# Doubling the gather ring of the summing layers and overlaying the staging buffers for edge types and pickers on layer tensors

A Trainium2 kernel in raw Bass, reviewed for correctness before it was run.

## The reference

~~~python
import numpy as np
import jax
import jax.numpy as jnp
def _softmax(x, axis=-1):
    return jax.nn.softmax(x, axis=axis)
def _gelu(x):
    return jax.nn.gelu(x, approximate=True)
def _silu(x):
    return jax.nn.silu(x)
def _sigmoid(x):
    return jax.nn.sigmoid(x)
def _layernorm(x, axis=-1, eps=1e-05):
    m = jnp.mean(x, axis=axis, keepdims=True)
    v = jnp.var(x, axis=axis, keepdims=True)
    return (x - m) / jnp.sqrt(v + eps)
def _scatter_add(tgt, idx, src, axis=0):
    return tgt.at[idx].add(src)
def _segment_sum(src, seg, n):
    return jax.ops.segment_sum(src, seg, n)
kernel_name = 'mk_gnn_resnorm_d4_gnn_r32_796942'
def setup_inputs(seed: int=0):
    np.random.seed(seed)
    _w = jnp.asarray
    def _rec_inputs():
        import jax
        import jax.numpy as jnp
        _gk = jax.random.key(seed)
        x = -0.0003713 + 1 * jax.random.normal(jax.random.fold_in(_gk, 1), (3125, 128), jnp.float32)
        _s = jax.random.randint(jax.random.fold_in(_gk, 2), (25000,), 0, 3125, jnp.int32)
        _d = jax.random.randint(jax.random.fold_in(_gk, 3), (25000,), 0, 3125, jnp.int32)
        _loop = jnp.arange(3125, dtype=jnp.int32)
        src = jnp.concatenate([_s, _d, _loop])
        dst = jnp.concatenate([_d, _s, _loop])
        _o = jnp.argsort(dst, stable=True)
        src = src[_o]
        dst = dst[_o]
        edge_type_16 = jax.random.randint(jax.random.fold_in(_gk, 13), (53125,), 0, 16, jnp.int32)
        edge_type_32 = jax.random.randint(jax.random.fold_in(_gk, 14), (53125,), 0, 32, jnp.int32)
        return (x, src, dst, edge_type_16, edge_type_32)
    x, src, dst, edge_type_16, edge_type_32 = _rec_inputs()
    def _L0_gnn_setup():
        import jax, jax.numpy as jnp
        import numpy as np
        N_NODES = 3125
        N_EDGES = 18750
        D_IN = 128
        D_OUT = 128
        N_REL = 16
        N_BASES = 2
        key = jax.random.key(seed)
        k1, k2, k3, k4, k5, k6 = jax.random.split(key, 6)
        x = jax.random.normal(k1, (N_NODES, D_IN), dtype=jnp.float32)
        edge_idx = jax.random.randint(k2, (2, N_EDGES), 0, N_NODES, dtype=jnp.int32)
        edge_type = jax.random.randint(k3, (N_EDGES,), 0, N_REL, dtype=jnp.int32)
        self_weight = jax.random.normal(k4, (D_IN, D_OUT), dtype=jnp.float32) * (2.0 / D_IN) ** 0.5
        bases = jax.random.normal(k5, (N_BASES, D_IN, D_OUT), dtype=jnp.float32) * (2.0 / (D_IN + D_OUT)) ** 0.5
        base_weights = jax.random.normal(k6, (N_REL, N_BASES), dtype=jnp.float32) * (2.0 / (N_REL + N_BASES)) ** 0.5
        return {'x': x, 'edge_idx': edge_idx, 'edge_type': edge_type, 'self_weight': self_weight, 'bases': bases, 'base_weights': base_weights}
    _L0_gnn_all = _L0_gnn_setup()
    _L0_gnn_in = {k: v for k, v in _L0_gnn_all.items() if k in ('self_weight', 'bases', 'base_weights')}
    del _L0_gnn_all
    def _L1_gnn_setup():
        import jax, jax.numpy as jnp
        import numpy as np
        N_NODES = 3125
        N_EDGES = 50000
        D = 128
        N_RELS = 32
        N_BASES = 4
        N_LAYERS = 2
        key = jax.random.key(seed)
        ks = jax.random.split(key, 8)
        feat = jax.random.normal(ks[0], (N_NODES, D), dtype=jnp.float32)
        src = jax.random.randint(ks[1], (N_EDGES,), 0, N_NODES, dtype=jnp.int32)
        dst = jax.random.randint(ks[2], (N_EDGES,), 0, N_NODES, dtype=jnp.int32)
        etype = jax.random.randint(ks[3], (N_EDGES,), 0, N_RELS, dtype=jnp.int32)
        scale = 1.0 / np.sqrt(D)
        basis = jax.random.normal(ks[4], (N_LAYERS, N_BASES, D, D), dtype=jnp.float32) * scale
        comp = jax.random.normal(ks[5], (N_LAYERS, N_RELS, N_BASES), dtype=jnp.float32)
        loop_w = jax.random.normal(ks[6], (N_LAYERS, D, D), dtype=jnp.float32) * scale
        bias = jnp.zeros((N_LAYERS, D), dtype=jnp.float32)
        return {'feat': feat, 'src': src, 'dst': dst, 'etype': etype, 'basis': basis, 'comp': comp, 'loop_w': loop_w, 'bias': bias}
    _L1_gnn_all = _L1_gnn_setup()
    _L1_gnn_in = {k: v for k, v in _L1_gnn_all.items() if k in ('basis', 'comp', 'loop_w', 'bias')}
    del _L1_gnn_all
    def _L2_gnn_setup():
        import jax, jax.numpy as jnp
        import numpy as np
        N_NODES = 3125
        N_EDGES = 20000
        IN_DIM = 128
        OUT_DIM = 128
        key = jax.random.key(seed)
        k1, k2, k3, k4 = jax.random.split(key, 4)
        x = jax.random.normal(k1, (N_NODES, IN_DIM), dtype=jnp.float32)
        edge_index = jax.random.randint(k2, (2, N_EDGES), 0, N_NODES, dtype=jnp.int64)
        bound = 1.0 / np.sqrt(IN_DIM)
        W = jax.random.uniform(k3, (OUT_DIM, IN_DIM), minval=-bound, maxval=bound, dtype=jnp.float32)
        b = jax.random.uniform(k4, (OUT_DIM,), minval=-bound, maxval=bound, dtype=jnp.float32)
        return {'x': x, 'edge_index': edge_index, 'W': W, 'b': b}
    _L2_gnn_all = _L2_gnn_setup()
    _L2_gnn_in = {k: v for k, v in _L2_gnn_all.items() if k in ('W', 'b')}
    del _L2_gnn_all
    def _L3_gnn_setup():
        import jax, jax.numpy as jnp
        import numpy as np
        N, E, IN_DIM, OUT_DIM, H = (50000, 25000, 128, 16, 8)
        key = jax.random.key(seed)
        ks = jax.random.split(key, 10)
        h = jax.random.normal(ks[0], (N, IN_DIM), dtype=jnp.float32)
        row = jnp.sort(jax.random.randint(ks[1], (E,), 0, N))
        col = jax.random.randint(ks[2], (E,), 0, N)
        s = 1.0 / np.sqrt(IN_DIM)
        Wq = jax.random.normal(ks[3], (IN_DIM, OUT_DIM * H), dtype=jnp.float32) * s
        Wk = jax.random.normal(ks[4], (IN_DIM, OUT_DIM * H), dtype=jnp.float32) * s
        Wv = jax.random.normal(ks[5], (IN_DIM, OUT_DIM * H), dtype=jnp.float32) * s
        bq = jnp.zeros((OUT_DIM * H,), jnp.float32)
        bk = jnp.zeros((OUT_DIM * H,), jnp.float32)
        bv = jnp.zeros((OUT_DIM * H,), jnp.float32)
        return {'h': h, 'Wq': Wq, 'bq': bq, 'Wk': Wk, 'bk': bk, 'Wv': Wv, 'bv': bv, 'row': row, 'col': col}
    _L3_gnn_all = _L3_gnn_setup()
    _L3_gnn_in = {k: v for k, v in _L3_gnn_all.items() if k in ('Wq', 'bq', 'Wk', 'bk', 'Wv', 'bv')}
    del _L3_gnn_all
    return {'x': x, 'src': src, 'dst': dst, 'edge_type_16': edge_type_16, 'edge_type_32': edge_type_32, 'L0_gnn_self_weight': _L0_gnn_in['self_weight'], 'L0_gnn_bases': _L0_gnn_in['bases'], 'L0_gnn_base_weights': _L0_gnn_in['base_weights'], 'L1_gnn_basis': _L1_gnn_in['basis'], 'L1_gnn_comp': _L1_gnn_in['comp'], 'L1_gnn_loop_w': _L1_gnn_in['loop_w'], 'L1_gnn_bias': _L1_gnn_in['bias'], 'L2_gnn_W': _L2_gnn_in['W'], 'L2_gnn_b': _L2_gnn_in['b'], 'L3_gnn_Wq': _L3_gnn_in['Wq'], 'L3_gnn_bq': _L3_gnn_in['bq'], 'L3_gnn_Wk': _L3_gnn_in['Wk'], 'L3_gnn_bk': _L3_gnn_in['bk'], 'L3_gnn_Wv': _L3_gnn_in['Wv'], 'L3_gnn_bv': _L3_gnn_in['bv']}
def reference(x, src, dst, edge_type_16, edge_type_32, L0_gnn_self_weight, L0_gnn_bases, L0_gnn_base_weights, L1_gnn_basis, L1_gnn_comp, L1_gnn_loop_w, L1_gnn_bias, L2_gnn_W, L2_gnn_b, L3_gnn_Wq, L3_gnn_bq, L3_gnn_Wk, L3_gnn_bk, L3_gnn_Wv, L3_gnn_bv):
    import jax
    import jax.numpy as jnp
    def _L0_gnn_ref(x, edge_idx, edge_type, self_weight, bases, base_weights):
        import jax, jax.numpy as jnp
        import numpy as np
        N_NODES = 3125
        N_EDGES = 18750
        D_IN = 128
        D_OUT = 128
        N_REL = 16
        N_BASES = 2
        heads = edge_idx[0]
        tails = edge_idx[1]
        gathered = x[heads]
        n_rel = base_weights.shape[0]
        def work_relation(acc, rel_inputs):
            rel, coef = rel_inputs
            rel_mask = (edge_type == rel)[:, None]
            msgs = jnp.where(rel_mask, gathered, 0.0)
            scattered = jnp.zeros_like(x).at[tails].add(msgs)
            w_rel = jnp.einsum('b,bio->io', coef, bases)
            return (acc + scattered @ w_rel, None)
        init = jnp.zeros((x.shape[0], bases.shape[2]), dtype=x.dtype)
        rel_out, _ = jax.lax.scan(work_relation, init, (jnp.arange(n_rel, dtype=edge_type.dtype), base_weights))
        return x @ self_weight + rel_out
    def _L1_gnn_ref(feat, src, dst, etype, basis, comp, loop_w, bias):
        import jax, jax.numpy as jnp
        import numpy as np
        N_NODES = 3125
        N_EDGES = 50000
        D = 128
        N_RELS = 32
        N_BASES = 4
        N_LAYERS = 2
        n_nodes = feat.shape[0]
        n_layers, n_bases = (basis.shape[0], basis.shape[1])
        h = feat
        for l in range(n_layers):
            h_src = h[src]
            c = comp[l][etype]
            msg = c[:, 0:1] * (h_src @ basis[l, 0])
            for b in range(1, n_bases):
                msg = msg + c[:, b:b + 1] * (h_src @ basis[l, b])
            agg = jax.ops.segment_sum(msg, dst, num_segments=n_nodes)
            h = jnp.tanh(agg + h @ loop_w[l] + bias[l])
        return h
    def _L2_gnn_ref(x, edge_index, W, b):
        import jax, jax.numpy as jnp
        import numpy as np
        N_NODES = 3125
        N_EDGES = 20000
        IN_DIM = 128
        OUT_DIM = 128
        src = edge_index[0]
        dst = edge_index[1]
        messages = x[src]
        agg = jax.ops.segment_sum(messages, dst, num_segments=x.shape[0])
        out = jax.nn.relu(agg @ W.T + b)
        return out
    def _L3_gnn_ref(h, Wq, bq, Wk, bk, Wv, bv, row, col):
        import jax, jax.numpy as jnp
        import numpy as np
        N, E, IN_DIM, OUT_DIM, H = (50000, 25000, 128, 16, 8)
        n = h.shape[0]
        scaling = OUT_DIM ** (-0.5)
        q = (h @ Wq + bq).reshape(n, OUT_DIM, H) * scaling
        k = (h @ Wk + bk).reshape(n, OUT_DIM, H)
        v = (h @ Wv + bv).reshape(n, OUT_DIM, H)
        s = jnp.einsum('edh,edh->eh', q[row], k[col])
        m = jax.ops.segment_max(s, row, num_segments=n)
        p = jnp.exp(s - m[row])
        z = jax.ops.segment_sum(p, row, num_segments=n)
        attn = p / z[row]
        out = jax.ops.segment_sum(attn[:, None, :] * v[col], row, num_segments=n)
        return out.reshape(n, -1)
    edge_index = jnp.stack([src, dst])
    x = _layernorm(x + _L0_gnn_ref(x, edge_index, edge_type_16, L0_gnn_self_weight, L0_gnn_bases, L0_gnn_base_weights), axis=-1)
    x = _layernorm(x + _L1_gnn_ref(x, src, dst, edge_type_32, L1_gnn_basis, L1_gnn_comp, L1_gnn_loop_w, L1_gnn_bias), axis=-1)
    x = _layernorm(x + _L2_gnn_ref(x, edge_index, L2_gnn_W, L2_gnn_b), axis=-1)
    x = _layernorm(x + _L3_gnn_ref(x, L3_gnn_Wq, L3_gnn_bq, L3_gnn_Wk, L3_gnn_bk, L3_gnn_Wv, L3_gnn_bv, src, dst), axis=-1)
    return x
_drawn_inputs = setup_inputs
def setup_inputs(seed=0):
    import zlib
    import numpy as np
    out = dict(_drawn_inputs(seed))
    spreads = {'L1_gnn_bias': (0.0, 0.1),
     'L3_gnn_bq': (0.0, 0.28),
     'L3_gnn_bk': (0.0, 0.8),
     'L3_gnn_bv': (0.0, 0.1)}
    factors = {}
    for name, (base, spread) in spreads.items():
        noise = np.random.default_rng([zlib.crc32(name.encode()), seed]).standard_normal(out[name].shape)
        drawn = base * np.exp(spread * noise) if base else spread * noise
        out[name] = jnp.asarray(drawn.astype(out[name].dtype))
    for name, factor in factors.items():
        out[name] = (out[name] * factor).astype(out[name].dtype)
    return out
~~~

## The kernel before

This version passed the check below.

Parts that the change does not touch are left out, as marked.

~~~python
import math
from contextlib import ExitStack
import concourse.bass as bass
from concourse import mybir
F32 = mybir.dt.float32
BF16 = mybir.dt.bfloat16
I32 = mybir.dt.int32
ALU = mybir.AluOpType
ACT = mybir.ActivationFunctionType
AX_X = mybir.AxisListType.X
P = 128
N = 3125
E = 53125
D = 128
NT = 25
NP = NT * P
EC = 416
EP = EC * P
R16, R32 = 16, 32
NCO = 10
HEADS, HD = 8, 16
GR = 2
NG = EC // GR
W = 24
BMAX = NP + 8
AGW = BMAX + W
GRING = 32
GP = GRING // GR
SRING = 4
PB = 4
CSTEP = 8
NSTEP = EC // CSTEP
LEAD = 12
LOADS = 32
def ready(t):
    share = min(1.0, P * (t + 1) / N)
    return min(NG, math.ceil((share * E + 5 * math.sqrt(E * share * (1 - share))) / (GR * P)) + 1)
READY = [ready(t) for t in range(NT)]
TILE_AT = {r: t for t, r in enumerate(READY)}
BLK = 32
RING = 32
GRP = 8
WRING = 4
SCAP = E + NT + BLK + 3 * RING
DEGS = 64
PAD_DST = 4095
HIST = 64
PIECE = 16
BIG = 3.0e38
LOW = -1.0e30
EPS = 1e-5
C_ID = 0
C_TRIL = C_ID + P
C_TRIU = C_TRIL + P
C_I64 = C_TRIU + P
C_D64 = C_I64 + HIST
C_I32 = C_D64 + DEGS
C_REL = C_I32 + BLK
C_EPS = C_REL + 1
C_ONE = C_EPS + 1
C_NODE = C_ONE + P
C_LIM = C_NODE + NT
C_W = C_LIM + NG
def constants():
    import numpy as np
    c = np.zeros((P, C_W), np.float32)
    r = np.arange(P)
    c[:, C_ID:C_ID + P] = np.eye(P)
    c[:, C_TRIL:C_TRIL + P] = r[:, None] < r[None, :]
    c[:, C_TRIU:C_TRIU + P] = r[:, None] > r[None, :]
    c[:, C_I64:C_I64 + HIST] = np.arange(HIST)
    c[:, C_D64:C_D64 + DEGS] = np.arange(DEGS)[::-1]
    c[:, C_I32:C_I32 + BLK] = np.arange(BLK)
    k = r % 64
    c[:, C_REL] = np.where(k < R16, k, np.where(k < R16 + R32, k - R16, -1))
    c[:, C_EPS] = EPS
    c[:, C_ONE:C_ONE + P] = 1.0
    c[:, C_NODE:C_NODE + NT] = r[:, None] * NT + np.arange(NT)[None, :]
    for t, g in enumerate(READY):
        if g < NG:
            c[:, C_LIM + g] = P * (t + 1)
    return c
def pickers():
    import numpy as np
    c = np.zeros((NSTEP, NSTEP // 4, P), np.float32)
    for j in range(NSTEP // 4):
        c[4 * j, j, 0:R16] = 1
        c[4 * j + 1, j, 64:64 + R16] = 1
        c[4 * j + 2, j, R16:R16 + R32] = 1
        c[4 * j + 3, j, 64 + R16:64 + R16 + R32] = 1
    return c.reshape(NSTEP, -1)
def bc(ap, axis, n):
    ap = ap.unsqueeze(axis)
    return ap.broadcast_to([*ap.shape[:axis], n, *ap.shape[axis + 1:]])
def program(nc, a, out):
    ctx = ExitStack()
    def sb(name, shape, dt=F32):
        return ctx.enter_context(nc.sbuf_tensor(name, shape, dt))
    def dram(name, shape, dt=F32):
        return nc.dram_tensor(name, shape, dt).ap()
    with ctx:
        d = {
            "hist": dram("hist_d", [2, HIST * HIST]),
            "node": dram("node_d", [NP, 4], I32),
            "stream": dram("stream_d", [P, SCAP], I32),
            "h": [a["x"]] + [dram(f"h{i}_d", [NP, D]) for i in range(1, 4)],
            "qx": dram("qx_d", [NP, 2 * D]),
            "kv": dram("kv_d", [NP, 2 * D]),
        }
        con = sb("con", [P, C_W])
        zrow = sb("zrow", [1, 512], BF16)
        dst_s = sb("dst_s", [P, EC], I32)
        with ExitStack() as mid:
            sum_layers(nc, mid, a, d, con, dst_s)
        node = sb("node", [P, NT, 4], I32)
        starts = sb("starts", [1, NT + 2], I32)
        with ExitStack() as mid:
            attention_prep(nc, mid, a, d, con, zrow, dst_s, node, starts)
        attention(nc, ctx, out, d, con, zrow, node, starts)
class Layer:
    def __init__(self, n, table, kind, nb, f0, weights, self_term, bias, x_in, x_res, x_out):
        self.n, self.table, self.kind, self.nb, self.f0 = n, table, kind, nb, f0
        self.weights, self.self_term, self.bias = weights, self_term, bias
        self.x_in, self.x_res, self.x_out = x_in, x_res, x_out
def sum_layers(nc, ctx, a, d, con, dst_s):
    def sb(name, shape, dt=F32):
        return ctx.enter_context(nc.sbuf_tensor(name, shape, dt))
    def psum(name, shape):
        return ctx.enter_context(nc.psum_tensor(name, shape, F32))
    def sem(name):
        return ctx.enter_context(nc.semaphore(name))
    ident = con[:, C_ID:C_ID + P]
    ones_row = con[0:1, C_ONE:C_ONE + P]
    iota = con[:, C_I64:C_I64 + W]
    w_self = sb("w_self", [P, D])
    w_bases = sb("w_bases", [P, 2, D])
    w_basis = sb("w_basis", [P, 2, 4, D])
    w_loop = sb("w_loop", [P, 2, D])
    w_lin = sb("w_lin", [P, D])
    w_qkv = sb("w_qkv", [P, 3 * D])
    b_rows = sb("b_rows", [1, 6 * D])
    wrel = sb("wrel", [P, 2 * NCO])
    wsplit = sb("wsplit", [P, 3, 2 * NCO], BF16)
    wrest = sb("wrest", [P, 2, 2 * NCO])
    idx = sb("idx", [P, EC], I32)
    base_b = sb("base_b", [P, NG], I32)
    last_r = sb("last_r", [1, NG], I32)
    span_r = sb("span_r", [1, 2, NG], I32)
    late_r = sb("late_r", [1, NG])
    npass_f = sb("npass_f", [1, 3])
    npass_i = sb("npass_i", [1, 1], I32)
    base_w = sb("base_w", [1, NG], I32)
    rel_0 = sb("rel_0", [P, EC])
    rel = sb("rel", [P, EC])
    typ = sb("typ", [NSTEP, 4, 512], I32)
    typ_b = sb("typ_b", [NSTEP, 4, 512], BF16)
    pick = sb("pick", [NSTEP, NSTEP // 4 * P])
    pick_b = sb("pick_b", [NSTEP, NSTEP // 4 * P], BF16)
    oht = sb("oht", [P, 2, 512], BF16)
    coef = sb("coef", [P, EC, NCO])
    XA = sb("XA", [P, NT, D])
    XB = sb("XB", [P, NT, D])
    H = sb("H", [P, NT, D])
    agg = sb("agg", [P, 4, AGW])
    G = sb("G", [P, GRING, D])
    S = sb("S", [P, SRING * GR, 4 * W])
    xt_s = sb("xt_s", [P, 2, D])
    y = sb("y", [P, 2, D])
    act_o = sb("act_o", [P, 2, D])
    bn6 = sb("bn6", [P, 2, 6])
    mv = sb("mv", [P, 2, 2])
    std = sb("std", [P, 2, 1])
    rstd = sb("rstd", [P, 2, 1])
    kv_s = sb("kv_s", [P, 3, 2 * D])
    p_g = psum("p_g", [P, PB, 512])
    p_xt = psum("p_xt", [P, 512])
    p_o = psum("p_o", [P, 512])
    p_a = psum("p_a", [P, 512])
    p_c = psum("p_c", [P, 512])
    s_idx, s_dst, s_typ, s_con, s_x, s_ww, s_b = (sem(f"s_{k}") for k in ("idx", "dst", "typ", "con", "x", "ww", "b"))
    s_prep, s_np, s_lay = sem("s_prep"), sem("s_np"), sem("s_lay")
    s_end, s_go = sem("s_end"), sem("s_go")
    s_arr = [sem(f"s_arr{k}") for k in range(GP)]
    s_pass = sem("s_pass")
    s_S, s_mm, s_added = sem("s_S"), sem("s_mm"), sem("s_added")
    s_pick, s_eq, s_cmm, s_cf = sem("s_pick"), sem("s_eq"), sem("s_cmm"), sem("s_cf")
    s_xtr, s_xtc, s_o, s_tanh = sem("s_xtr"), sem("s_xtc"), sem("s_o"), sem("s_tanh")
    s_y, s_bs, s_ba, s_std, s_rs, s_done = (sem(f"s_{k}") for k in ("y", "bs", "ba", "std", "rs", "done"))
    s_qkv, s_kv, s_st = sem("s_qkv"), sem("s_kv"), sem("s_st")
    s_kvst = [sem(f"s_kvst{k}") for k in range(3)]
    per_pass = range(s_pass.num, s_kvst[2].num + 1)
    L = [
        Layer(0, d["h"][0], "res", 2, 0, [w_bases[:, b, :] for b in range(2)], w_self[:], None, XA, XA, XB),
        Layer(1, d["h"][1], "tanh", 4, 2, [w_basis[:, 0, b, :] for b in range(4)], w_loop[:, 0, :], b_rows[:, 0:D],
              XB, None, H),
        Layer(2, d["h"][2], "tanh_res", 4, 6, [w_basis[:, 1, b, :] for b in range(4)], w_loop[:, 1, :],
              b_rows[:, D:2 * D], H, XB, XA),
        Layer(3, d["h"][3], "relu_res", 1, None, [w_lin[:]], None, b_rows[:, 2 * D:3 * D], None, XA, XB),
    ]
    END = NG + 16
    def tile_at(i):
        return TILE_AT.get(i)
    def step_at(i):
        return i // 4 if i % 4 == 0 and 0 <= i // 4 < NSTEP else None
    def passes(eng, npass, turn, body):
        with eng.Fori(0, npass):
            body()
            eng.reg_add(turn, turn, 1)
            eng.sem_inc(s_end, 1)
            eng.wait_ge(s_go, eng.snap(turn, min_val=1, max_val=1000))
            eng.nop(nofuse=True)
    block = nc.Block()
    with block:
        @block.sync
        def _(sp):
            sp.dma_start(idx[:], a["src"]).then_inc(s_idx, 16)
            sp.dma_start(dst_s[:], a["dst"]).then_inc(s_dst, 16)
            sp.dma_start(base_b[:], a["base"].partition_broadcast(P)).then_inc(s_dst, 16)
            sp.dma_start(last_r[:], a["last"]).then_inc(s_dst, 16)
            sp.dma_start(typ[:], a["typ"]).then_inc(s_typ, 16)
            sp.dma_start(pick[:], a["pick"]).then_inc(s_typ, 16)
            sp.dma_start(wrel[:], a["wrel"]).then_inc(s_typ, 16)
            sp.dma_start(XA[:], a["x"].rearrange("(t p) d -> p t d", p=P)).then_inc(s_x, 16)
            turn = sp.alloc_register("turn_sp")
            sp.reg_mov(turn, 0)
            sp.wait_ge(s_np, 7)
            npass = sp.value_load(npass_i[0:1, 0:1], min_val=1, max_val=200)
            for l in L:
                def body(l=l):
                    if l.kind == "relu_res":
                        for t in range(NT):
                            rows = slice(t * P, (t + 1) * P)
                            sp.wait_ge(s_kv, t + 1)
                            sp.dma_start(d["kv"][rows, :], kv_s[:, t % 3, :]).then_inc(s_kvst[t % 3], 16)
                            sp.dma_start(d["qx"][rows, 0:D], H[:, t, :]).then_inc(s_st, 16)
                            sp.dma_start(d["qx"][rows, D:2 * D], l.x_out[:, t, :]).then_inc(s_st, 16)
                        sp.wait_ge(s_st, 16 * 2 * NT)
                        for k in range(3):
                            sp.wait_ge(s_kvst[k], 16 * len(range(k, NT, 3)))
                    else:
                        for t in range(NT):
                            sp.wait_ge(s_done, t + 1)
                            sp.dma_start(d["h"][l.n + 1][t * P:(t + 1) * P, :], l.x_out[:, t, :]).then_inc(s_st, 16)
                        sp.wait_ge(s_st, 16 * NT)
                passes(sp, npass, turn, body)
        @block.gpsimd
        def _(pool):
            turn = pool.alloc_register("turn_pool")
            pool.reg_mov(turn, 0)
            pool.wait_ge(s_np, 7)
            npass = pool.value_load(npass_i[0:1, 0:1], min_val=1, max_val=200)
            pool.wait_ge(s_idx, 16)
            for l in L:
                def body(l=l):
                    for c in range(EC):
                        g = c // GR
                        if g >= GP and c % (4 * GR) == 0:
                            pool.wait_ge(s_mm, g - GP + 4)
                        pool.indirect_dma_start(G[:, c % GRING, :], None, l.table,
                                                bass.IndirectOffsetOnAxis(ap=idx[:, c:c + 1], axis=0)
                                                ).then_inc(s_arr[g % GP], 16)
                passes(pool, npass, turn, body)
        @block.tensor
        def _(pe):
            turn = pe.alloc_register("turn_pe")
            pe.reg_mov(turn, 0)
            pe.wait_ge(s_con, 16)
            pe.wait_ge(s_ww, 16 * 7)
            pe.wait_ge(s_x, 16)
            pe.wait_ge(s_np, 7)
            npass = pe.value_load(npass_i[0:1, 0:1], min_val=1, max_val=200)
            pe.wait_ge(s_prep, 6)
            def coef_pick(s):
                if s > 0:
                    pe.wait_ge(s_eq, s)
                pe.matmul(p_a[:], pick_b[:, s // 4 * P:(s // 4 + 1) * P], typ_b[:, s % 4, :], start=True,
                          stop=True).then_inc(s_pick, 1)
            def coef_sum(s):
                pe.wait_ge(s_eq, s + 1)
                if s > 0:
                    pe.wait_ge(s_cf, s)
                for j in range(4):
                    for k in range(3):
                        last = pe.matmul(p_c[:, j * 2 * NCO:(j + 1) * 2 * NCO], oht[:, s % 2, j * P:(j + 1) * P],
                                         wsplit[:, k, :], start=(k == 0), stop=(k == 2))
                last.then_inc(s_cmm, 1)
            def sums(l, g, landed):
                width = l.nb * W
                pe.wait_ge(s_S, g + 1)
                if g >= PB:
                    pe.wait_ge(s_added, g - PB + 1)
                pe.wait_ge(s_arr[g % GP], landed + 16 * GR * (g // GP + 1))
                for k in range(GR):
                    c = g * GR + k
                    last = pe.matmul(p_g[:, g % PB, 0:width], G[:, c % GRING, :], S[:, c % (SRING * GR), 0:width],
                                     start=(k == 0), stop=(k == GR - 1))
                last.then_inc(s_mm, 1)
            def transposed(l, t):
                if t > 0:
                    pe.wait_ge(s_xtc, t)
                pe.transpose(p_xt[:, 0:D], l.x_in[:, t, :], ident).then_inc(s_xtr, 1)
            def product(l, t):
                pe.wait_ge(s_added, READY[t])
                if l.self_term is not None:
                    pe.wait_ge(s_xtc, t + 1)
                if t > 0:
                    pe.wait_ge({"res": s_y, "relu_res": s_y, "tanh": s_done, "tanh_res": s_tanh}[l.kind], t)
                rows = slice(t * P, (t + 1) * P)
                for b in range(l.nb):
                    last = pe.matmul(p_o[:, 0:D], agg[:, b, rows], l.weights[b], start=(b == 0),
                                     stop=(b == l.nb - 1 and l.self_term is None and l.bias is None))
                if l.self_term is not None:
                    last = pe.matmul(p_o[:, 0:D], xt_s[:, t % 2, :], l.self_term, start=False, stop=(l.bias is None))
                if l.bias is not None:
                    last = pe.matmul(p_o[:, 0:D], ones_row, l.bias, start=False, stop=True)
                last.then_inc(s_o, 1)
            def x3_transposed(l, t):
                pe.wait_ge(s_done, t + 1)
                if t > 0:
                    pe.wait_ge(s_xtc, t)
                pe.transpose(p_xt[:, 0:D], l.x_out[:, t, :], ident).then_inc(s_xtr, 1)
            def qkv(l, t):
                pe.wait_ge(s_xtc, t + 1)
                if t > 0:
                    pe.wait_ge(s_kv, t)
                pe.matmul(p_a[:, 0:3 * D], xt_s[:, t % 2, :], w_qkv[:], start=True, stop=False)
                pe.matmul(p_a[:, 0:3 * D], ones_row, b_rows[:, 3 * D:6 * D], start=False, stop=True).then_inc(s_qkv, 1)
            for l in L:
                def body(l=l):
                    landed = pe.snap(turn, min_val=0, max_val=1000) * (16 * EC // GP)
                    for i in range(-LEAD, END):
                        if l.n == 0:
                            if (s := step_at(i + 12)) is not None:
                                coef_pick(s)
                            if (s := step_at(i + 8)) is not None:
                                coef_sum(s)
                        if 0 <= i < NG:
                            sums(l, i, landed)
                        if l.self_term is not None and (t := tile_at(i + 2)) is not None:
                            transposed(l, t)
                        if (t := tile_at(i - 3)) is not None:
                            product(l, t)
                        if l.kind == "relu_res":
                            if (t := tile_at(i - 10)) is not None:
                                x3_transposed(l, t)
                            if (t := tile_at(i - 12)) is not None:
                                qkv(l, t)
                passes(pe, npass, turn, body)
        @block.scalar
        def _(act):
            act.dma_start(con[:], a["con"]).then_inc(s_con, 16)
            for w, name in ((w_self, "w_self"), (w_bases, "w_bases"), (w_basis, "w_basis"), (w_loop, "w_loop"),
                            (w_lin, "w_lin"), (w_qkv, "w_qkv"), (b_rows, "b_rows")):
                act.dma_start(w[:], a[name]).then_inc(s_ww, 16)
            turn = act.alloc_register("turn_act")
            act.reg_mov(turn, 0)
            act.wait_ge(s_con, 16)
            act.wait_ge(s_np, 7)
            npass = act.value_load(npass_i[0:1, 0:1], min_val=1, max_val=200)
            def coef_out(s):
                act.wait_ge(s_cmm, s + 1)
                act.activation(coef[:, s * CSTEP:(s + 1) * CSTEP, :].rearrange("p c f -> p (c f)"),
                               p_c[:, 0:CSTEP * NCO], ACT.Copy).then_inc(s_cf, 1)
            def copy_transposed(l, t):
                act.wait_ge(s_xtr, t + 1)
                if t >= 2:
                    act.wait_ge(s_qkv if l.kind == "relu_res" else s_o, t - 1)
                act.activation(xt_s[:, t % 2, :], p_xt[:, 0:D], ACT.Copy).then_inc(s_xtc, 1)
            def tanh(l, t):
                act.wait_ge(s_o, t + 1)
                if l.kind == "tanh":
                    act.activation(l.x_out[:, t, :], p_o[:, 0:D], ACT.Tanh).then_inc(s_done, 1)
                else:
                    if t >= 2:
                        act.wait_ge(s_y, t - 1)
                    act.activation(act_o[:, t % 2, :], p_o[:, 0:D], ACT.Tanh).then_inc(s_tanh, 1)
            def deviation(l, t):
                act.wait_ge(s_ba, t + 1)
                if t >= 2:
                    act.wait_ge(s_rs, t - 1)
                act.activation(std[:, t % 2, :], mv[:, t % 2, 1:2], ACT.Sqrt, bias=con[:, C_EPS:C_EPS + 1],
                               scale=1.0).then_inc(s_std, 1)
            def qkv_out(l, t):
                act.wait_ge(s_qkv, t + 1)
                if t >= 3:
                    act.wait_ge(s_kvst[t % 3], 16 * (t // 3))
                act.activation(H[:, t, :], p_a[:, 0:D], ACT.Copy, scale=float(HD) ** -0.5)
                act.activation(kv_s[:, t % 3, :], p_a[:, D:3 * D], ACT.Copy).then_inc(s_kv, 1)
            for l in L:
                def body(l=l):
                    for i in range(-LEAD, END):
                        if l.n == 0 and (s := step_at(i + 6)) is not None:
                            coef_out(s)
                        if l.self_term is not None and (t := tile_at(i + 1)) is not None:
                            copy_transposed(l, t)
                        if l.kind in ("tanh", "tanh_res") and (t := tile_at(i - 4)) is not None:
                            tanh(l, t)
                        if l.kind != "tanh" and (t := tile_at(i - 8)) is not None:
                            deviation(l, t)
                        if l.kind == "relu_res":
                            if (t := tile_at(i - 11)) is not None:
                                copy_transposed(l, t)
                            if (t := tile_at(i - 13)) is not None:
                                qkv_out(l, t)
                passes(act, npass, turn, body)
        @block.vector
        def _(dve):
            dve.wait_ge(s_dst, 48)
            dve.tensor_tensor(rel_0[:].rearrange("p (g k) -> p g k", k=GR), dst_s[:].rearrange("p (g k) -> p g k", k=GR),
                              bc(base_b[:], 2, GR), ALU.subtract).then_inc(s_prep, 1)
            dve.tensor_tensor(span_r[:, 0], last_r[:], base_b[0:1, :], ALU.subtract).then_inc(s_prep, 1)
            dve.wait_ge(s_prep, 2)
            dve.tensor_scalar(span_r[:, 1], span_r[:, 0], 683.0, None, ALU.mult).then_inc(s_np, 1)
            dve.wait_ge(s_con, 16)
            dve.tensor_tensor(late_r[:], base_b[0:1, :], con[0:1, C_LIM:C_LIM + NG], ALU.is_lt).then_inc(s_np, 1)
            dve.wait_ge(s_np, 2)
            dve.tensor_scalar(span_r[:, 0], span_r[:, 1], 14, None, ALU.logical_shift_right).then_inc(s_np, 1)
            dve.tensor_reduce(npass_f[:, 0:1], late_r[:], AX_X, ALU.max).then_inc(s_np, 1)
            dve.wait_ge(s_np, 4)
            dve.tensor_reduce(npass_f[:, 1:2], span_r[:, 0], AX_X, ALU.max).then_inc(s_np, 1)
            dve.wait_ge(s_np, 5)
            dve.tensor_tensor(npass_f[:, 2:3], npass_f[:, 0:1], npass_f[:, 1:2], ALU.add).then_inc(s_np, 1)
            dve.wait_ge(s_np, 6)
            dve.tensor_scalar(npass_i[:], npass_f[:, 2:3], 1.0, None, ALU.add).then_inc(s_np, 1)
            dve.wait_ge(s_np, 7)
            npass = dve.value_load(npass_i[0:1, 0:1], min_val=1, max_val=200)
            turn = dve.alloc_register("turn_dve")
            dve.reg_mov(turn, 0)
            dve.wait_ge(s_typ, 48)
            dve.tensor_copy(typ_b[:], typ[:]).then_inc(s_prep, 1)
            dve.tensor_copy(pick_b[:], pick[:])
            dve.tensor_copy(wsplit[:, 0, :], wrel[:]).then_inc(s_prep, 1)
            dve.wait_ge(s_prep, 4)
            dve.tensor_tensor(wrest[:, 0], wrel[:], wsplit[:, 0, :], ALU.subtract).then_inc(s_b, 1)
            dve.wait_ge(s_b, 1)
            dve.tensor_copy(wsplit[:, 1, :], wrest[:, 0]).then_inc(s_b, 1)
            dve.wait_ge(s_b, 2)
            dve.tensor_tensor(wrest[:, 1], wrest[:, 0], wsplit[:, 1, :], ALU.subtract).then_inc(s_prep, 1)
            dve.wait_ge(s_prep, 5)
            dve.tensor_copy(wsplit[:, 2, :], wrest[:, 1]).then_inc(s_prep, 1)
            base_regs = [dve.alloc_register(f"base{k}") for k in range(LOADS)]
            def coef_eq(s):
                dve.wait_ge(s_pick, s + 1)
                if s >= 2:
                    dve.wait_ge(s_cmm, s - 1)
                dve.tensor_scalar(oht[:, s % 2, :], p_a[:], con[:, C_REL:C_REL + 1], None,
                                  ALU.is_equal).then_inc(s_eq, 1)
            def factors(l, g):
                if l.n == 0 and g % 4 == 0:
                    dve.wait_ge(s_cf, g // 4 + 1)
                if g >= SRING:
                    dve.wait_ge(s_mm, g - SRING + 1)
                c0 = g * GR
                slot = c0 % (SRING * GR)
                if l.f0 is None:
                    dve.tensor_tensor(S[:, slot:slot + GR, 0:W], bc(iota, 1, GR), bc(rel[:, c0:c0 + GR], 2, W),
                                      ALU.is_equal).then_inc(s_S, 1)
                    return
                for k in range(GR):
                    c = c0 + k
                    last = dve.scalar_tensor_tensor(S[:, slot + k, 0:l.nb * W].rearrange("p (b w) -> p b w", w=W),
                                                    bc(iota, 1, l.nb), rel[:, c:c + 1],
                                                    bc(coef[:, c, l.f0:l.f0 + l.nb], 2, W), ALU.is_equal, ALU.mult)
                last.then_inc(s_S, 1)
            def add(l, g):
                if g % LOADS == 0:
                    n = min(LOADS, NG - g)
                    dve.load(base_regs[0:n], base_w[0:1, g:g + n])
                off = dve.snap(base_regs[g % LOADS], min_val=0, max_val=BMAX)
                if g > 0:
                    dve.wait_ge(s_added, g)
                dve.wait_ge(s_mm, g + 1)
                place = agg[:, 0:l.nb, bass.ds(off, W)]
                dve.tensor_tensor(place, place, p_g[:, g % PB, 0:l.nb * W].rearrange("p (b w) -> p b w", w=W),
                                  ALU.add).then_inc(s_added, 1)
            def residual(l, t):
                if l.kind == "tanh_res":
                    dve.wait_ge(s_tanh, t + 1)
                    dve.tensor_tensor(y[:, t % 2, :], act_o[:, t % 2, :], l.x_res[:, t, :], ALU.add).then_inc(s_y, 1)
                    return
                dve.wait_ge(s_o, t + 1)
                if l.kind == "res":
                    dve.tensor_tensor(y[:, t % 2, :], p_o[:, 0:D], l.x_res[:, t, :], ALU.add).then_inc(s_y, 1)
                else:
                    dve.scalar_tensor_tensor(y[:, t % 2, :], p_o[:, 0:D], 0.0, l.x_res[:, t, :], ALU.max,
                                             ALU.add).then_inc(s_y, 1)
            def normalise(l, t):
                dve.wait_ge(s_rs, t + 1)
                dve.tensor_scalar(l.x_out[:, t, :], y[:, t % 2, :], mv[:, t % 2, 0:1], rstd[:, t % 2, :], ALU.subtract,
                                  ALU.mult).then_inc(s_done, 1)
            for l in L:
                dve.tensor_copy(rel[:], rel_0[:]).then_inc(s_lay, 1)
                dve.tensor_copy(base_w[:], base_b[0:1, :]).then_inc(s_lay, 1)
                dve.memset(agg[:, 0:l.nb, :], 0.0).then_inc(s_lay, 1)
                dve.wait_ge(s_lay, 3 * (l.n + 1))
                if l.n == 0:
                    dve.wait_ge(s_x, 16)
                with dve.Fori(0, npass):
                    for i in range(-LEAD, END):
                        if l.n == 0 and (s := step_at(i + 10)) is not None:
                            coef_eq(s)
                        if 0 <= i < NG:
                            factors(l, i)
                        if 0 <= i - 2 < NG:
                            add(l, i - 2)
                        if l.kind != "tanh":
                            if (t := tile_at(i - 5)) is not None:
                                residual(l, t)
                            if (t := tile_at(i - 6)) is not None:
                                dve.wait_ge(s_y, t + 1)
                                dve.bn_stats(bn6[:, t % 2, :], y[:, t % 2, :]).then_inc(s_bs, 1)
                            if (t := tile_at(i - 7)) is not None:
                                dve.wait_ge(s_bs, t + 1)
                                if t >= 2:
                                    dve.wait_ge(s_done, t - 1)
                                dve.bn_aggr(mv[:, t % 2, :], bn6[:, t % 2, :]).then_inc(s_ba, 1)
                            if (t := tile_at(i - 8)) is not None:
                                dve.wait_ge(s_std, t + 1)
                                dve.reciprocal(rstd[:, t % 2, :], std[:, t % 2, :]).then_inc(s_rs, 1)
                            if (t := tile_at(i - 9)) is not None:
                                normalise(l, t)
                        if i == NG + 2:
                            dve.tensor_scalar(rel[:], rel[:], -float(W), None, ALU.add).then_inc(s_pass, 1)
                            dve.tensor_scalar(base_w[:], base_w[:], float(W), float(BMAX), ALU.add,
                                              ALU.min).then_inc(s_pass, 1)
                    dve.wait_ge(s_pass, 2)
                    dve.reg_add(turn, turn, 1)
                    dve.wait_ge(s_end, dve.snap(turn, min_val=1, max_val=1000) * 4)
                    dve.nop(nofuse=True)
                    dve.sem_clear(per_pass)
                    dve.sem_inc(s_go, 1)
def tile_slots(eng, starts, t):
    lo = eng.value_load(starts[0:1, bass.ds(t, 1)], min_val=0, max_val=E + NT)
    hi = eng.value_load(starts[0:1, bass.ds(t + 1, 1)], min_val=1, max_val=E + NT)
    return lo, hi
def attention_prep(nc, ctx, a, d, con, zrow, dst_s, node, starts):
    def sb(name, shape, dt=F32):
        return ctx.enter_context(nc.sbuf_tensor(name, shape, dt))
    def psum(name, shape):
        return ctx.enter_context(nc.psum_tensor(name, shape, F32))
    def sem(name):
        return ctx.enter_context(nc.semaphore(name))
    ident = con[:, C_ID:C_ID + P]
    deg = node[:, :, 2].bitcast(F32)
    s_z, s_v, s_hi, s_hused, s_hist = sem("s_z"), sem("s_v"), sem("s_hi"), sem("s_hused"), sem("s_hist")
    s_pe, s_hd, s_dn, s_pos = sem("s_pe"), sem("s_hd"), sem("s_dn"), sem("s_pos")
    s_nd, s_node, s_starts = sem("s_nd"), sem("s_node"), sem("s_starts")
    s_bi, s_bg, s_bw = sem("s_bi"), sem("s_bg"), sem("s_bw")
    dhi = sb("dhi", [P, EC], I32)
    dlo = sb("dlo", [P, EC], I32)
    ohi = sb("ohi", [P, 2, PIECE, HIST], BF16)
    olo = sb("olo", [P, 2, PIECE, HIST], BF16)
    hdeg = sb("hdeg", [HIST, 4, HIST])
    dn = sb("dn", [P, 2, NT])
    dmin = sb("dmin", [P, NT])
    ohb = sb("ohb", [P, DEGS, NT])
    zer = sb("zer", [P, DEGS * NT])
    rank = sb("rank", [P, DEGS, NT])
    cinc = sb("cinc", [P, 2, DEGS])
    other = sb("other", [P, DEGS])
    posf = sb("posf", [P, NT])
    pos = sb("pos", [P, NT], I32)
    nrec = sb("nrec", [P, NT, 4], I32)
    tmax = sb("tmax", [NT, 2])
    srow = sb("srow", [1, 2 * NT])
    zslots = sb("zslots", [P, 3 * RING], I32)
    bcur = sb("bcur", [P, 1])
    bidx = sb("bidx", [P, 1], I32)
    bbuf = sb("bbuf", [P, BLK], I32)
    p_hist = psum("p_hist", [HIST, HIST])
    p_small = psum("p_small", [P, 512])
    V_SUMS, V_ROWS = 5, 7
    block = nc.Block()
    with block:
        @block.sync
        def _(sp):
            sp.wait_ge(s_v, V_ROWS)
            sp.dma_start(d["hist"][0].rearrange("(a b) -> a b", b=HIST), hdeg[:, 0, :]).then_inc(s_hd, 16)
            sp.dma_start(d["hist"][1].rearrange("(a b) -> a b", b=HIST), hdeg[:, 2, :]).then_inc(s_hd, 16)
            sp.wait_ge(s_hd, 32)
            sp.dma_start(dn[:, 0, :], d["hist"][0, 0:NP].rearrange("(p t) -> p t", t=NT)).then_inc(s_dn, 16)
            sp.dma_start(dn[:, 1, :], d["hist"][1, 0:NP].rearrange("(p t) -> p t", t=NT)).then_inc(s_dn, 16)
            sp.wait_ge(s_nd, 16 * NT)
            sp.dma_start(node[:], d["node"].rearrange("(t p) w -> p t w", p=P)).then_inc(s_node, 16)
            sp.wait_ge(s_starts, 1)
            total = sp.value_load(starts[0:1, NT:NT + 1], min_val=NT, max_val=E + NT)
# ... lines 587 to 721 left out
def attention(nc, ctx, out, d, con, zrow, node, starts):
    def sb(name, shape, dt=F32):
        return ctx.enter_context(nc.sbuf_tensor(name, shape, dt))
    def psum(name, shape):
        return ctx.enter_context(nc.psum_tensor(name, shape, F32))
    def sem(name):
        return ctx.enter_context(nc.semaphore(name))
    ident = con[:, C_ID:C_ID + P]
    sl = sb("sl", [P, RING], I32)
    G = sb("G2", [P, RING, 2 * D])
    PV = sb("PV", [P, WRING, D])
    prod = sb("prod", [P, D])
    QX = sb("QX", [P, NT, 2 * D])
# ... lines 735 to 792 left out
    STEPS, FINS = 13, 4
    Vb = sb("Vb", [P, BLK, D])
    S = sb("scores", [P, BLK, HEADS])
# ... lines 796 to 950 left out
def layout(i):
# ... lines 952 to 954 left out
    chunks = lambda v: f(v.reshape(EC, P).T)
    steps = lambda v: v.reshape(NSTEP, 4, 2, P).transpose(0, 2, 1, 3).reshape(NSTEP // 4, 4, 2, 512)
    src = edges(i["src"], 0)
    ends = edges(i["dst"], N).reshape(NG, GR * P)
    typ = np.stack([steps(edges(i["edge_type_16"], 0)), steps(edges(i["edge_type_32"], 0))], 2)
    wrel = np.zeros((2, 64, 2, NCO), np.float32)
    for k in range(2):
# ... lines 962 to 964 left out
    return {
# ... lines 966 to 970 left out
        "last": f(ends[:, -1])[None],
        "typ": f(typ.transpose(0, 2, 3, 1, 4).reshape(NSTEP, 4, 512)),
        "pick": pickers(),
        "wrel": wrel.reshape(P, 2 * NCO),
        "con": constants(),
# ... lines 976 to 984 left out
def kernel(**inputs):
# ... lines 986 to 991 left out
    aps = {k[3:]: nc.dram_tensor(k, v.shape, _mybir.dt.from_np(v.dtype), kind="ExternalInput").ap()
           for k, v in arrays.items()}
    out = nc.dram_tensor("out_x", (N, D), _mybir.dt.float32, kind="ExternalOutput").ap()
# ... lines 995 to 998 left out
~~~

## The change

The change doubles the ring of gathered source rows in the four summing layers from 32 to 64 chunks, so the indirect DMAs of GpSimd can run further ahead of the TensorE one-hot matmuls. To pay for the extra 16 KiB per partition, the int32 `typ` and fp32 `pick` staging buffers stop being tensors of their own. They become views into `H` and `XB`, which are not written until after the bf16 copies of those inputs have been made. The slot count, the arrival semaphores and the waits all follow from `GRING` and `GP`.

~~~diff
--- before.py
+++ after.py
@@ -23,9 +23,9 @@
 NG = EC // GR
 W = 24
 BMAX = NP + 8
 AGW = BMAX + W
-GRING = 32
+GRING = 64
 GP = GRING // GR
 SRING = 4
 PB = 4
 CSTEP = 8
@@ -151,17 +151,17 @@
     npass_i = sb("npass_i", [1, 1], I32)
     base_w = sb("base_w", [1, NG], I32)
     rel_0 = sb("rel_0", [P, EC])
     rel = sb("rel", [P, EC])
-    typ = sb("typ", [NSTEP, 4, 512], I32)
     typ_b = sb("typ_b", [NSTEP, 4, 512], BF16)
-    pick = sb("pick", [NSTEP, NSTEP // 4 * P])
     pick_b = sb("pick_b", [NSTEP, NSTEP // 4 * P], BF16)
     oht = sb("oht", [P, 2, 512], BF16)
     coef = sb("coef", [P, EC, NCO])
     XA = sb("XA", [P, NT, D])
     XB = sb("XB", [P, NT, D])
     H = sb("H", [P, NT, D])
+    typ = H[0:NSTEP].rearrange("p t d -> p (t d)")[:, 0:4 * 512].bitcast(I32).rearrange("p (f e) -> p f e", f=4)
+    pick = XB[0:NSTEP].rearrange("p t d -> p (t d)")[:, 0:NSTEP // 4 * P]
     agg = sb("agg", [P, 4, AGW])
     G = sb("G", [P, GRING, D])
     S = sb("S", [P, SRING * GR, 4 * W])
     xt_s = sb("xt_s", [P, 2, D])
@@ -216,10 +216,10 @@
             sp.dma_start(idx[:], a["src"]).then_inc(s_idx, 16)
             sp.dma_start(dst_s[:], a["dst"]).then_inc(s_dst, 16)
             sp.dma_start(base_b[:], a["base"].partition_broadcast(P)).then_inc(s_dst, 16)
             sp.dma_start(last_r[:], a["last"]).then_inc(s_dst, 16)
-            sp.dma_start(typ[:], a["typ"]).then_inc(s_typ, 16)
-            sp.dma_start(pick[:], a["pick"]).then_inc(s_typ, 16)
+            sp.dma_start(typ, a["typ"]).then_inc(s_typ, 16)
+            sp.dma_start(pick, a["pick"]).then_inc(s_typ, 16)
             sp.dma_start(wrel[:], a["wrel"]).then_inc(s_typ, 16)
             sp.dma_start(XA[:], a["x"].rearrange("(t p) d -> p t d", p=P)).then_inc(s_x, 16)
             turn = sp.alloc_register("turn_sp")
             sp.reg_mov(turn, 0)
@@ -426,10 +426,10 @@
             npass = dve.value_load(npass_i[0:1, 0:1], min_val=1, max_val=200)
             turn = dve.alloc_register("turn_dve")
             dve.reg_mov(turn, 0)
             dve.wait_ge(s_typ, 48)
-            dve.tensor_copy(typ_b[:], typ[:]).then_inc(s_prep, 1)
-            dve.tensor_copy(pick_b[:], pick[:])
+            dve.tensor_copy(typ_b[:], typ).then_inc(s_prep, 1)
+            dve.tensor_copy(pick_b[:], pick)
             dve.tensor_copy(wsplit[:, 0, :], wrel[:]).then_inc(s_prep, 1)
             dve.wait_ge(s_prep, 4)
             dve.tensor_tensor(wrest[:, 0], wrel[:], wsplit[:, 0, :], ALU.subtract).then_inc(s_b, 1)
             dve.wait_ge(s_b, 1)
~~~

## The check

The check is the build for the chip, then a run in the instruction-level simulator with its race detector on. The run must end, and the outputs must be finite and agree with the reference within bounds. The ways it can end:

A. it passes
B. a data race: two accesses to the same memory (SBUF, PSUM or DRAM) that nothing orders, a PSUM bank conflict among them
C. a semaphore race: a wait that different increments can meet, or an increment or clear that is not ordered with a wait and can change what the wait sees
D. deadlock or hang: instructions wait on each other for ever, whether the build finds the cycle, the simulator stops, or the run times out
E. NaN or inf turns up in an output or on the way
F. wrong values: finite, but they differ from the reference by more than the check allows
G. a read of memory that was never written or still holds another tile's data, or an access out of bounds
H. the build refuses the kernel: no space, an operand or instruction that the hardware rules do not allow, or a check of the builder such as low-precision accumulation
I. the chip stops the program with an error

## The review, before the run

**Space.** `G` grows from 16384 to 32768 bytes per partition, while `typ` (8192) and `pick` (6656) go away, a net gain of 1536. Adding up every tensor live in `sum_layers`, with `con`, `zrow` and `dst_s`, gives about 186.7 KB. The Trainium skill's SBUF page puts the usable amount near 208 KiB, so it fits. `s_arr` grows from 16 to 32 semaphores, about 68 in this block, under the 256 on the core, of which some are reserved.

**Overlay of `typ` on `H`.** The view needs 2048 of the 3200 words in a row, and the bitcast keeps the width. The DMA is covered by `dve.wait_ge(s_typ, 48)`. The first later write of `H` is layer 1's tanh on ScalarE, which follows `s_o`. That follows PE's `wait_ge(s_prep, 6)`, and so the copy into `typ_b`. Safe.

**Overlay of `pick` on `XB`.** It needs 1664 of 3200 words. `XB` is first written by `normalise` in layer 0 on the same VectorE queue, after several semaphore waits that follow the copy. Safe.

**Ring reuse within a pass.** GpSimd waits `s_mm >= g - GP + 4` on every fourth group. Groups g..g+3 therefore overwrite slots only after groups g-32..g-29 were multiplied. Each arrival semaphore has one group in flight. Safe.

**Arrival counts across passes.** This place deserves the least trust. `s_arr` is created before `s_pass`, so it lies outside `per_pass` and is never cleared. PE compensates with `landed = turn * (16 * EC // GP)`. That assumes every arrival semaphore receives the same number of increments per pass.

- Before: `NG` = 208 groups over 16 semaphores is 13 groups each. 13 × 2 DMAs × 16 = 416, and 16 × 416 // 16 = 416. Exact.
- After: 208 over 32 is 6.5. Semaphores 0–15 receive 7 groups, or 224. Semaphores 16–31 receive 6 groups, or 192. The formula gives 208 for all of them.

The first pass has `turn` = 0 and is right. `turn` is not reset between layers, so layer 1 (or a second pass of layer 0) always runs with `turn` >= 1.

With `turn` = 1 and g = 0, PE waits for `s_arr[0] >= 208 + 32 = 240`. The semaphore already stands at 224. The gathers of chunks 0 and 1 each add 16, nothing orders their completions, and either one (or a mixture) reaches 240. The wait no longer proves that both chunks landed, yet the next two matmuls read both `G` slots. The wait is ambiguous first, and the reads of `G` are unordered as a consequence. The Trainium skill's DMA page warns of this case, where two in-flight DMAs share a semaphore and a partial count is waited on.

With `turn` = 1 and g = 16, the semaphore stands at 192 and reaches 224 once group 16 lands, but PE wants 240. The next increment comes from group 48, which GpSimd issues only after `s_mm >= 20`. PE is stuck at 16 matmul groups, so this is a true deadlock if the run gets that far.

The ambiguous wait at g = 0 comes earlier in PE's program than the deadlock, and the race detector is on. The semaphore check applies at the wait, before the matmul touches `G`. The main doubt is whether the tool reports the wait, the read of `G`, or only the later stall.

**Other checks.** PSUM use, the `p_g` ring, coefficient steps and numerics are untouched. The four `s_end` increments per pass still match `turn * 4`.

Chances: A 2%, B 23%, C 43%, D 27%, E 1%, F 1%, G 1%, H 2%, I 0%.

Forecast: C

## The result

The version failed with a semaphore race.

~~~text
SemaphoreRace: PE (I-7739) waits for semaphore $112 s_arr0 >= 240, which can be met by Pool (I-1706) (incremented it to 240) and also by Pool (I-1709) (incremented it to 256): on hardware the wait may pass after either.
~~~

## The repair

A later version passed the same check. Against the failing version:

~~~diff
--- before.py
+++ after.py
@@ -283,19 +283,19 @@
                     for k in range(3):
                         last = pe.matmul(p_c[:, j * 2 * NCO:(j + 1) * 2 * NCO], oht[:, s % 2, j * P:(j + 1) * P],
                                          wsplit[:, k, :], start=(k == 0), stop=(k == 2))
                 last.then_inc(s_cmm, 1)
             def sums(l, g, landed):
                 width = l.nb * W
                 pe.wait_ge(s_S, g + 1)
                 if g >= PB:
                     pe.wait_ge(s_added, g - PB + 1)
-                pe.wait_ge(s_arr[g % GP], landed + 16 * GR * (g // GP + 1))
+                pe.wait_ge(s_arr[g % GP], landed[g % GP >= NG % GP] + 16 * GR * (g // GP + 1))
                 for k in range(GR):
                     c = g * GR + k
                     last = pe.matmul(p_g[:, g % PB, 0:width], G[:, c % GRING, :], S[:, c % (SRING * GR), 0:width],
                                      start=(k == 0), stop=(k == GR - 1))
                 last.then_inc(s_mm, 1)
             def transposed(l, t):
                 if t > 0:
                     pe.wait_ge(s_xtc, t)
                 pe.transpose(p_xt[:, 0:D], l.x_in[:, t, :], ident).then_inc(s_xtr, 1)
@@ -321,19 +321,20 @@
                 pe.transpose(p_xt[:, 0:D], l.x_out[:, t, :], ident).then_inc(s_xtr, 1)
             def qkv(l, t):
                 pe.wait_ge(s_xtc, t + 1)
                 if t > 0:
                     pe.wait_ge(s_kv, t)
                 pe.matmul(p_a[:, 0:3 * D], xt_s[:, t % 2, :], w_qkv[:], start=True, stop=False)
                 pe.matmul(p_a[:, 0:3 * D], ones_row, b_rows[:, 3 * D:6 * D], start=False, stop=True).then_inc(s_qkv, 1)
             for l in L:
                 def body(l=l):
-                    landed = pe.snap(turn, min_val=0, max_val=1000) * (16 * EC // GP)
+                    now = pe.snap(turn, min_val=0, max_val=1000)
+                    landed = [now * (16 * GR * len(range(k, NG, GP))) for k in (0, GP - 1)]
                     for i in range(-LEAD, END):
                         if l.n == 0:
                             if (s := step_at(i + 12)) is not None:
                                 coef_pick(s)
                             if (s := step_at(i + 8)) is not None:
                                 coef_sum(s)
                         if 0 <= i < NG:
                             sums(l, i, landed)
                         if l.self_term is not None and (t := tile_at(i + 2)) is not None:
~~~

## Why

**The fault.** `s_arr` is created before `s_pass`, so `per_pass = range(s_pass.num, s_kvst[2].num + 1)` does not cover it, and `dve.sem_clear(per_pass)` never resets it. PE makes up for the missing reset with `landed = pe.snap(turn, min_val=0, max_val=1000) * (16 * EC // GP)`. Its factor `16 * EC // GP` is what an average arrival semaphore gains per pass. It is what every semaphore gains only if `GP` divides `NG`.

`NG` is 208. With `GRING = 32`, `GP` is 16 and each semaphore takes 13 groups. 13 × `GR` × 16 = 416, and 16 × 416 // 16 = 416, so the formula was exact. With `GRING = 64`, `GP` is 32 and 208 / 32 is 6.5:

| semaphores | groups per pass | real gain | `landed` per pass |
|---|---|---|---|
| 0 to 15 | 7 | 224 | 208 |
| 16 to 31 | 6 | 192 | 208 |

**How the message comes about.** In the first pass `turn` is 0, and PE's waits on `s_arr0` are 32, 64 and so on up to 224. None of them is 240.

At `turn` = 1 and g = 0 the wait is 208 + 16·2·1 = 240. The semaphore already stands at 224. Chunks 0 and 1 of that pass each add 16 and go to the same semaphore. The first completion makes 240 and the second 256. These are the two values the tool names, `incremented it to 240` and `incremented it to 256`. Nothing orders the two completions, so the wait can pass after either one. The right target is 256, which is reached only when both have landed.

`turn` is set to 0 once per engine and carried from layer to layer. The pass is therefore either a second pass of layer 0 or the first pass of layer 1. The message does not say which.

**What lay behind it.** At `turn` = 1 and g = 16, PE waits for 240 on a semaphore that stands at 192 and reaches 224 with group 16. In code order GpSimd issues groups 16 to 47 first. It then holds group 48, the next contributor, behind `s_mm` >= 48 − 32 + 4 = 20. PE has signalled only 16 groups when it reaches its g = 16 wait. PE would wait for group 48, and GpSimd would wait for PE's groups 16 to 19. This deadlock follows from the arithmetic. It was not run, because the check stopped earlier.

**The repair.** `landed = [now * (16 * GR * len(range(k, NG, GP))) for k in (0, GP - 1)]` counts the groups for both classes of semaphore. `len(range(0, 208, 32))` is 7 and gives 224; `len(range(31, 208, 32))` is 6 and gives 192. `landed[g % GP >= NG % GP]` picks the second value from slot 16 on, since 208 % 32 = 16. At `turn` = 1, g = 0 now waits for 256 and g = 16 for 224. Each value is reached only when both gathers of the group have landed.

This cures the fault. The wait again proves the arrival of both chunks, and the stall at g = 16 goes with it. With `GP` = 16 the remainder is 0, every slot takes `landed[1]`, and that is the old 416.

The line `now = pe.snap(...)` only names the register value so that it can be used twice.

**What has nothing to do with it.** The repair leaves `GRING = 64` and the overlays of `typ` on `H` and of `pick` on `XB` as they were, and that version passed. The overlays are therefore not part of the fault.

## On a chip

Yes. The Trainium skill's DMA page says that two DMAs in flight on one semaphore can fill a partial count between them, so PE could multiply rows of `G` that have not all landed. By the code's own counts, PE would then also hang at g = 16 of the first pass with `turn` >= 1, since `s_arr[16]` stops at 224 against a wait for 240; no chip run is shown.

## The review in hindsight

The review named the cause, the wait and the letter. The deciding step was to ask which semaphores `per_pass` leaves uncleared, and then to divide 208 groups by 16 and by 32: "Semaphores 0–15 receive 7 groups, or 224. Semaphores 16–31 receive 6 groups, or 192. The formula gives 208 for all of them." From there it worked out "`s_arr[0] >= 208 + 32 = 240`" with the semaphore at 224; 240 is the wait value in the tool's message.

It also put the failures in program order: the ambiguous wait at g = 0 comes before the stall at g = 16, so C ranked above D. Its remaining doubt was whether the tool would report the wait, the read of `G` or only the later stall; the message settles that in favour of the wait.

Its clearance of the two overlays is borne out by the repaired version, which keeps them and passes. No real flaw shows.

## What to carry to other kernels

When a ring's size changes, redo the count of increments for each semaphore of the ring, not for the average: check whether the slot count divides the number of uses per pass. This matters most for semaphores that are never cleared and whose targets are carried across passes by a formula. The first pass, with a zero carry, hides the error, so work out the second pass with numbers for one slot below the remainder and one above it. Where two DMAs in flight at once share a semaphore, a target that falls between their increments proves the arrival of neither.
